# A change to a kernel

A Trainium2 kernel in raw Bass. Each change is traced through the code before it is run; then its result is given, and at the end why.

## The inputs

The reference program's inputs, by name, type and shape:

~~~text
x: float32 [32, 256, 512]
ctx_512: float32 [32, 256, 256]
L0_xattn_Wq: float32 [512, 512]
L0_xattn_bq: float32 [512]
L0_xattn_Wk: float32 [256, 512]
L0_xattn_bk: float32 [512]
L0_xattn_Wv: float32 [256, 512]
L0_xattn_bv: float32 [512]
L0_xattn_gamma: float32 [512]
L0_xattn_beta: float32 [512]
L1_xattn_Wq: float32 [512, 512]
L1_xattn_bq: float32 [512]
L1_xattn_Wk: float32 [256, 512]
L1_xattn_bk: float32 [512]
L1_xattn_Wv: float32 [256, 512]
L1_xattn_bv: float32 [512]
L1_xattn_Wo: float32 [512, 512]
L1_xattn_bo: float32 [512]
~~~

## The kernel

This version passes the check below. Parts that the changes do not touch are left out, as marked.

~~~python
from contextlib import ExitStack
import concourse.bass as bass
from concourse import mybir
F32 = mybir.dt.float32
F32R = mybir.dt.float32r
ALU = mybir.AluOpType
ACT = mybir.ActivationFunctionType
AX_X = mybir.AxisListType.X
P = 128
BANKS = 8
LOWEST = -3.4028235e38
EPS = 1e-6
FRONT = {"xT", "cT", "rb", "y", "s0", "rs", "wc", "pr"}
def tiles(name, n):
    return [(name, k) for k in range(n)]
STEADY = (tiles("xT", 4) + tiles("cT", 2) + tiles("y", 2) + tiles("nT", 4) + tiles("rb", 1) + tiles("s0", 2)
          + tiles("y1", 2) + [("wc", 0), ("rs", 0), ("wc", 1)] + tiles("s1", 2) + tiles("pr", 2) + tiles("pt", 2)
          + [("pr", 2), ("pc", 0), ("pr", 3), ("pc", 1)] + tiles("out", 4))
# ... lines 19 to 26 stand in the diff
        if t[0] in ("rb", "rs"):
            bank[t] = (turn + (3 if t[0] == "rb" else 4)) % BANKS
        else:
            bank[t] = turn % BANKS
            turn += 1
    bank.update(zip(PREP0 + PREP1A + PREP1B + PREP1C, PREP_BANKS))
    return bank
BANK = place_banks()
def front_only(order):
    return [t for t in order if t[0] in FRONT]
def insert_after(order, tile, extra):
    at = order.index(tile) + 1
    return order[:at] + extra + order[at:]
# ... lines 40 to 49 stand in the diff
        self.pairs, self.known, self.j = pairs, known, j
        self.front = j is not None or known < pairs
        self.back = j is not None or known > 0
        self.parity = known % 2
        self.before_last, self.last = j is None and known == pairs - 1, j is None and known == pairs
    def times(self, per, plus):
        return self.known * per + plus if self.j is None else self.j * (2 * per) + (self.known * per + plus)
    def loads(self):
        n = 16 * (self.known // 2 + 1)
        return n if self.j is None else self.j * 16 + n
    def next_loads(self):
        n = 16 * ((self.known + 1) // 2 + 1)
        return n if self.j is None else self.j * 16 + n
    @property
    def more(self):
        return self.j is not None or self.known < self.pairs - 1
    def fill(self, tile):
        b = BANK[tile]
        def upto(order, end):
            return sum(1 for t in order[:end] if BANK[t] == b)
        if self.j is None and self.known == 0:
            return upto(FIRST, FIRST.index(tile) + 1)
        first, steady = upto(FIRST, len(FIRST)), upto(STEADY, len(STEADY))
        if self.last:
            before = first + (self.known - 2) * steady + upto(BEFORE_LAST, len(BEFORE_LAST))
            return before + upto(LAST, LAST.index(tile) + 1)
        return self.times(steady, first - steady + upto(STEADY, STEADY.index(tile) + 1))
def two_cross_attentions(nc, x, ctx, wq0, bq0, wk0, bk0, wv0, bv0, gamma, beta,
                         wq1, bq1, wk1, bk1, wv1, bv1, wo1, bo1, out):
    S, T, D = x.shape
    M, C = ctx.shape[1:]
    PAIRS = S // 2
    KD, KC = D // P, C // P
    J = 2 * T // P
# ... lines 84 to 89 left out
    with ExitStack() as whole:
        def sb(name, shape, dt=F32, scope=whole):
            return scope.enter_context(nc.sbuf_tensor(name, shape, dt))
        def pair(name, shape, scope=whole):
            return sb(name + "_hi", shape, F32R, scope), sb(name + "_lo", shape, F32R, scope)
        def sem(name):
            return whole.enter_context(nc.semaphore(name))
        psum = [whole.enter_context(nc.psum_tensor(f"bank{b}", [P, 512], F32)) for b in range(BANKS)]
        ident = sb("ident", [P, P])
        ones_r = sb("ones_r", [P, P], F32R)
        terms = [sb("terms0", [P, KD + KC + 1]), sb("terms1", [P, KD + KC + 1])]
        ccol = [t[:, KD:KD + KC + 1] for t in terms]
        gamma_col, bv1_col = sb("gamma_col", [P, KD]), sb("bv1_col", [P, KD])
        gscale = sb("gscale", [P, KD])
# ... lines 104 to 108 left out
        WVO = pair("wvo", [P, KC, D])
# ... lines 110 to 112 left out
        beta_b = sb("beta_b", [P, D])
# ... lines 114 to 120 left out
        N = sb("n", [P, J, D])
        prod = [sb("prod0", [P, D]), sb("prod1", [P, D])]
        bias2 = sb("bias2", [P, D])
# ... lines 124 to 126 left out
        CT_even, CN_even = pair("cT_even", [P, KC, J * P]), pair("cn_even", [P, J, C])
        with ExitStack() as stage0:
            wq0_sb = sb("wq0_sb", [P, KD, D], scope=stage0)
# ... lines 130 to 135 stand in the diff
        WC = pair("wc", [P, 2, KC, T])
        CT, CN = [CT_even, CT_odd], [CN_even, CN_odd]
        with ExitStack() as stage1:
            wq1_sb = sb("wq1_sb", [P, KD, D], scope=stage1)
            wqT1 = sb("wqT1", [P, KD, D], scope=stage1)
            wk1_sb = sb("wk1_sb", [P, KC, D], scope=stage1)
            wkT1 = sb("wkT1", [P, KD, C], scope=stage1)
            wv1_sb = sb("wv1_sb", [P, KC, D], scope=stage1)
            wvT1 = sb("wvT1", [P, KD, C], scope=stage1)
            wo1_sb = sb("wo1_sb", [P, KD, D], scope=stage1)
            bo1_b = sb("bo1_b", [P, D], scope=stage1)
            bq0_b = sb("bq0_b", [P, D], scope=stage1)
            bk0_b = sb("bk0_b", [P, D], scope=stage1)
            bq1_b = sb("bq1_b", [P, D], scope=stage1)
            bk1_b = sb("bk1_b", [P, D], scope=stage1)
            betaq = sb("betaq", [P, KD], scope=stage1)
            dots = [sb(f"dots{n}", [P, KD + KC + 1], scope=stage1) for n in range(2)]
# ... lines 153 to 155 left out
        PC = pair("pc", [P, 2, KC, T])
# ... lines 157 to 165 left out
        filled = [sem(f"filled{b}") for b in range(BANKS)]
        emptied = [sem(f"emptied{b}") for b in range(BANKS)]
        x_loaded = [sem("x_even_loaded"), sem("x_odd_loaded")]
        ctx_loaded = sem("ctx_loaded")
        last_stored = sem("last_stored")
        ROWS = 4
        rows_in_or_stored = sem("rows_in_or_stored")
        wq0_loaded = [sem(f"wq0_block{k}_loaded") for k in range(KD)]
        loaded = {n: sem(f"{n}_loaded") for n in
                  ("wk0", "wv0", "rows0", "rows1", "cols", "wq1", "wk1", "wv1", "wo1")}
# ... lines 176 to 181 stand in the diff
        cn_lo, w_lo_added = sem("cn_lo_ready"), sem("w_lo_added")
        r0_ready, r0s_ready, exp0_ready = sem("r0_ready"), sem("r0s_ready"), sem("exp0_ready")
        xprod_ready, r1s_ready = sem("xprod_ready"), sem("r1s_ready")
        neg0_ready, rinv0_ready = sem("neg0_ready"), sem("rinv0_ready")
        bias_ready, x_biased = sem("bias_ready"), sem("x_biased")
        stats_ready, mv_ready = sem("stats_ready"), sem("mv_ready")
        var_ready, rstd_ready, n_ready = sem("var_ready"), sem("rstd_ready"), sem("n_ready")
        prod_ready, r1_ready = sem("prod_ready"), sem("r1_ready")
        negmx1_ready, neg1_ready, rinv1_ready = sem("negmx1_ready"), sem("neg1_ready"), sem("rinv1_ready")
        scaled_ready, resid_ready = sem("scaled_ready"), sem("resid_ready")
        block = whole.enter_context(nc.Block())
        def at(tile):
            return psum[BANK[tile]]
        def wait_filled(eng, it, name, k=0):
            eng.wait_ge(filled[BANK[name, k]], it.fill((name, k)))
        def wait_emptied(eng, it, name, k=0):
            eng.wait_ge(emptied[BANK[name, k]], it.fill((name, k)))
        before_last = Iteration(PAIRS, PAIRS - 1)
# ... lines 200 to 211 left out
        def _(sp):
# ... lines 213 to 220 left out
            for k in range(KD):
                sp.dma_start(wq0_sb[:, k, :], wq0[k * P:(k + 1) * P, :]).then_inc(wq0_loaded[k], 16)
            sp.dma_start(wk0_sb[:], wk0.rearrange("(k p) e -> p k e", p=P)).then_inc(loaded["wk0"], 16)
            for t, v in ((bq0_b, bq0), (bk0_b, bk0)):
                sp.dma_start(t[:], v.partition_broadcast(P)).then_inc(loaded["rows0"], 16)
            sp.dma_start(XN[0][:], rows_of(x_rows, 0)).then_inc(x_loaded[0], 16)
            sp.dma_start(ctxn[:], rows_of(ctx_rows, 0)).then_inc(ctx_loaded, 16)
            sp.dma_start(wv0_sb[:], wv0.rearrange("(k p) e -> p k e", p=P)).then_inc(loaded["wv0"], 16)
            for t, v in ((bv0_b, bv0), (gamma_b, gamma), (beta_b, beta), (bo1_b, bo1)):
                sp.dma_start(t[:], v.partition_broadcast(P)).then_inc(rows_in_or_stored, 16)
            sp.dma_start(wq1_sb[:], wq1.rearrange("(k p) e -> p k e", p=P)).then_inc(loaded["wq1"], 16)
            for t, v in ((bq1_b, bq1), (bk1_b, bk1)):
                sp.dma_start(t[:], v.partition_broadcast(P)).then_inc(loaded["rows1"], 16)
            with nc.allow_non_contiguous_dma("two vectors, one element per partition"):
                for t, v in ((gamma_col, gamma), (bv1_col, bv1)):
# ... lines 236 to 242 stand in the diff
                    cT_filled = known_early(it, it.fill(("cT", KC - 1)))
                    cn_cut = known_early(it, it.times(1, 1))
                if it.back and not it.last:
                    finished = known_early(it, it.times(J * P, -J * P))
                    n_made = known_early(it, it.times(J, 0))
                    out_made = [known_early(it, it.fill(("out", j))) for j in range(J)]
                if it.more:
                    if it.back:
# ... lines 251 to 256 stand in the diff
                if it.back and not it.before_last and not it.last:
                    for j in range(J):
                        sp.wait_ge(emptied[BANK["out", j]], out_made[j])
                    sp.dma_start(rows_of(out_rows, finished), R[:]).then_inc(rows_in_or_stored, 16)
                if it.last:
                    for j in range(J):
                        wait_emptied(sp, *((it, "late", j) if j in LATE else (before_last, "out", j)))
                    sp.dma_start(rows_of(out_rows, (PAIRS - 2) * J * P), R[:]).then_inc(rows_in_or_stored, 16)
                    for j in range(J):
                        wait_emptied(sp, it, "out", j)
                        start = ((PAIRS - 1) * J + j) * P
                        sp.dma_start(out_rows[start:start + P, :], residual_of(it)[:, j, :]).then_inc(last_stored, 16)
            run(sp, iteration)
            sp.wait_ge(rows_in_or_stored, 16 * (ROWS + PAIRS - 1))
            sp.wait_ge(last_stored, 16 * J)
        @block.tensor
        def _(pe):
            def begin(it, name, k=0):
                n = it.fill((name, k))
                if it.j is not None or n > 1:
                    pe.wait_ge(emptied[BANK[name, k]], n - 1)
                return at((name, k))
            def end(mm, name, k=0):
                mm.then_inc(filled[BANK[name, k]], 1)
            def passes(w, m):
                return ((w[0], m[0]), (w[0], m[1]), (w[1], m[0]))
            def product(dst, terms, last=True, first=True):
                for n, (w, m) in enumerate(terms):
                    mm = pe.matmul(dst, w, m, start=first and n == 0, stop=last and n == len(terms) - 1)
                return mm
            def transposes(it, name, k, blocks):
                dst = begin(it, name, k)
# ... lines 289 to 291 left out
            def weight_products(it, L, wqT, wkT):
                for k in range(KD):
                    g, h = divmod(k, 2)
                    if h == 0:
                        dst = begin(it, f"wqk{L}", g)
# ... lines 297 to 314 left out
            def prepare0(it):
# ... lines 316 to 325 left out
                pe.wait_ge(u_ready, 1)
                spread(it, "u0", terms[0])
            def prepare1a(it):
                pe.wait_ge(loaded["wq1"], 16)
                for e in range(KD):
                    transposes(it, "wqT1", e, [wq1_sb[:, k, e * P:(e + 1) * P] for k in range(KD)])
                transpose_kv(it, "wkT1", wk1_sb, loaded["wk1"])
# ... lines 333 to 339 stand in the diff
                spread(it, "u1", terms[1])
                for g in range(2):
                    wait_emptied(pe, it, "wvT1", g)
                pe.wait_ge(loaded["wo1"], 16)
                for c in range(KC):
# ... lines 345 to 354 stand in the diff
                for k in range(KD):
                    transposes(it, "xT", k, [xn[:, j, k * P:(k + 1) * P] for j in range(J)])
# ... lines 357 to 363 left out
            def project(it, name, source, wqk, src):
                dst = [begin(it, name, c) for c in range(KC)]
# ... lines 366 to 373 left out
            def spread_r0(it):
                pe.wait_ge(r0s_ready, it.times(1, 1))
                spread(it, "rb", r0s)
            def scores0(it):
# ... lines 378 to 382 left out
                for b in range(2):
                    dst = begin(it, "s0", b)
# ... lines 385 to 393 left out
            def scores1(it):
# ... lines 395 to 397 left out
                for b in range(2):
                    dst = begin(it, "s1", b)
# ... lines 400 to 407 left out
            def weigh(it, name, b, cn, probs):
                dst = begin(it, name, b)
# ... lines 410 to 421 left out
            def row_sums(it):
                pe.wait_ge(w_lo_added, it.times(1, 1))
                dst = begin(it, "rs")
# ... lines 425 to 429 left out
            def apply(it, name, j, source, left, right):
                b, tt = divmod(j, RT)
                if tt == 0:
                    wait_emptied(pe, before_last if name == "late" else it, source, b)
                dst = begin(it, name, j)
                terms = []
                for ct in range(KC):
                    terms += passes([h[:, b, ct, tt * P:(tt + 1) * P] for h in left], [h[:, ct, :] for h in right])
                end(product(dst[:], terms), name, j)
            def iteration(it):
                begin_it = it.j is None and it.known == 0
                if begin_it:
                    prepare0(it)
                if it.front:
                    transpose_inputs(it)
                    project(it, "y", "xT", WQK[0], XT)
                if begin_it:
# ... lines 447 to 452 stand in the diff
                if begin_it:
                    prepare1b(it)
                if it.back:
                    project(it, "y1", "nT", WQK[1], NT)
                if it.last:
                    apply(it, "late", 2, "pc", PC, WVO)
                if it.front:
# ... lines 460 to 489 left out
        def _(act):
            def round_bank(it, name, k, dst, bias=None):
                wait_filled(act, it, name, k)
                if bias is not None:
                    i = act.activation(dst, at((name, k))[:], ACT.Identity, bias=bias)
                else:
                    i = act.activation(dst, at((name, k))[:], ACT.Copy)
                i.then_inc(hi[name] if name in hi else prep_hi, 1)
            def copy_bank(it, name, k, dst):
                wait_filled(act, it, name, k)
                act.activation(dst, at((name, k))[:], ACT.Copy).then_inc(emptied[BANK[name, k]], 1)
            def two(t, g):
                return t[:, 2 * g:2 * g + 2, :].rearrange("p k c -> p (k c)")
            def round_weights(it, L, k, scale):
                g, h = divmod(k, 2)
                wait_filled(act, it, f"wqk{L}", g)
                act.activation(WQK[L][0][:, k, :], at((f"wqk{L}", g))[:, h * C:(h + 1) * C], ACT.Copy,
                               scale=scale).then_inc(prep_hi, 1)
            def prepare0(it):
# ... lines 509 to 514 left out
                act.wait_ge(c_ready, 1)
# ... lines 516 to 520 left out
            def prepare1b(it):
                for g in range(2):
                    copy_bank(it, "wvT1", g, two(wvT1, g))
                act.wait_ge(gscale_ready, 1)
                for k in range(KD):
                    round_weights(it, 1, k, gscale[:, k:k + 1])
# ... lines 527 to 538 stand in the diff
                        if mt == 0:
                            act.wait_ge(neg0_ready, it.times(2, b + 1))
# ... lines 541 to 546 stand in the diff
                        q = b * RM + mt
                        act.activation(W[0][:, b, mt, :], probs0(b, mt), ACT.Copy,
                                       scale=rinv0[:, q:q + 1]).then_inc(hi["w"], 1)
            def softmax1(it):
                for b in range(2):
# ... lines 552 to 556 left out
                    e.then_inc(emptied[BANK["s1", b]], 1)
            def bias_of_rows(it, j):
                wait_emptied(act, it, "rs")
                act.activation(bias[j], bv0_b[:], ACT.Copy, scale=rs[:, j:j + 1]).then_inc(bias_ready, 1)
            def row_terms(it, blocks, back):
                for j in blocks:
                    act.wait_ge(prod_ready, it.times(J, j + 1 - back * J))
                    act.activation(prod[j % 2][:], prod[j % 2][:], ACT.Copy,
# ... lines 565 to 570 stand in the diff
                    act.wait_ge(xprod_ready, it.times(J, j + 1))
                    act.activation(xprod[:, j, :], xprod[:, j, :], ACT.Copy,
                                   accum_out=r0[:, j:j + 1]).then_inc(r0_ready, 1)
                act.wait_ge(r0_ready, it.times(J, 2 * J))
                act.activation(r0s[:], r0[:], ACT.Identity, bias=ccol[0][:, KC:KC + 1]).then_inc(r0s_ready, 1)
            def halves(t, b):
                return t[:, b].rearrange("p k t -> p (k t)")
            def iteration(it):
                begin_it = it.j is None and it.known == 0
                if begin_it:
                    prepare0(it)
                if it.front:
                    for k in range(KD):
                        round_bank(it, "xT", k, XT[0][:, k, :])
                    for c in range(KC):
                        round_bank(it, "cT", c, CT[it.parity][0][:, c, :])
                    act.wait_ge(ctx_loaded, it.times(16, 16))
# ... lines 588 to 594 stand in the diff
                    for c in range(KC):
                        round_bank(it, "y", c, Y[0][:, c, :], bias=ccol[0][:, c:c + 1])
                if begin_it:
                    prepare1a(it)
# ... lines 599 to 616 stand in the diff
                    for j in range(2, J):
# ... lines 618 to 626 stand in the diff
                    for b in range(2):
# ... lines 628 to 634 stand in the diff
        def _(dve):
            counted = {"prep": 0, "dots": 0}
            def low(it, name, k, dst, high, bias=None, per=0, back=0):
                dve.wait_ge(hi[name], it.times(per, k + 1 - back * per))
                src = at((name, k))[:]
                if bias is not None:
                    i = dve.scalar_tensor_tensor(dst, src, bias, high.bitcast(F32), ALU.add, ALU.subtract)
                else:
                    i = dve.tensor_tensor(dst, src, high.bitcast(F32), ALU.subtract)
                i.then_inc(emptied[BANK[name, k]], 1)
            def low_weights(it, name, k, parts, bank_parts, scales):
                counted["prep"] += len(parts)
                dve.wait_ge(prep_hi, counted["prep"])
                for (high, lo), src, scale in zip(parts, bank_parts, scales):
                    i = dve.scalar_tensor_tensor(lo, src, scale, high.bitcast(F32), ALU.mult, ALU.subtract)
                i.then_inc(emptied[BANK[name, k]], 1)
            def low_wqk(it, L, scale_of):
                for g in range(KD // 2):
                    bank = at((f"wqk{L}", g))
                    low_weights(it, f"wqk{L}", g, [[h[:, 2 * g + n, :] for h in WQK[L]] for n in range(2)],
                                [bank[:, n * C:(n + 1) * C] for n in range(2)],
                                [scale_of(2 * g + n) for n in range(2)])
            def dot(dst, a, b):
                n = counted["dots"]
                counted["dots"] += 1
                if n >= J:
                    dve.wait_ge(dots_ready, n - J + 1)
                i = dve.tensor_tensor_reduce(N[:, n % J, :], a, b, 1.0, 0.0, ALU.mult, ALU.add, dst)
                i.then_inc(dots_ready, 1)
            def dots_done():
                dve.wait_ge(dots_ready, counted["dots"])
            def wq_bk(L, wq, bk):
                for k in range(KD):
                    dot(dots[L][:, k:k + 1], wq[:, k, :], bk[:])
            def wk_bq(L, wk, bq, bk):
                for c in range(KC):
                    dot(dots[L][:, KD + c:KD + c + 1], wk[:, c, :], bq[:])
                dot(dots[L][:, KD + KC:], bk[:], bq[:])
                dots_done()
                dve.tensor_scalar(ccol[L], dots[L][:, KD:], SCALE, None, ALU.mult).then_inc(c_ready, 1)
            def prepare0(it):
                for e in (1, 3):
                    wait_filled(dve, it, "wqT0", e)
                    dve.tensor_copy(wqT0[:, e, :], at(("wqT0", e))[:]).then_inc(emptied[BANK["wqT0", e]], 1)
                wait_filled(dve, it, "wkT0", 1)
                dve.tensor_copy(wkT0[:, 2:4, :].rearrange("p k c -> p (k c)"), at(("wkT0", 1))[:])\
                   .then_inc(emptied[BANK["wkT0", 1]], 1)
                dve.wait_ge(loaded["rows0"], 16 * 2)
                dve.wait_ge(loaded["wk0"], 16)
                wk_bq(0, wk0_sb, bq0_b, bk0_b)
                for k in range(KD):
                    dve.wait_ge(wq0_loaded[k], 16)
                wq_bk(0, wq0_sb, bk0_b)
                dots_done()
                dve.tensor_scalar(terms[0][:, :KD], dots[0][:, :KD], SCALE, None, ALU.mult).then_inc(u_ready, 1)
                low_wqk(it, 0, lambda k: SCALE)
            def prepare1a(it):
                dve.wait_ge(loaded["cols"], 16 * 2)
                dve.tensor_scalar(gscale[:], gamma_col[:], SCALE, None, ALU.mult).then_inc(gscale_ready, 1)
                dve.wait_ge(rows_in_or_stored, 16 * ROWS)
                dve.tensor_tensor(bo1_b[:], bo1_b[:], beta_b[:], ALU.add).then_inc(beta_added, 1)
            def cut_v0(it):
                dve.wait_ge(wv0_hi, 1)
                dve.tensor_tensor(WV0[1][:], wv0_sb[:], WV0[0][:].bitcast(F32), ALU.subtract).then_inc(wv0_ready, 1)
# ... lines 699 to 718 stand in the diff
                wk_bq(1, wk1_sb, bq1_b, bk1_b)
            def finish_beta(it):
                dve.wait_ge(beta_added, 1)
# ... lines 722 to 730 stand in the diff
                for j in range(J):
                    if j:
                        dve.wait_ge(r0_ready, j)
                    dve.tensor_tensor_reduce(RB[:], XN[0][:, j, :], u_b[0][:], 1.0, 0.0, ALU.mult,
                                             ALU.add, r0[:, j:j + 1]).then_inc(r0_ready, 1)
                dve.wait_ge(r0_ready, J)
                dve.tensor_scalar(r0s[:], r0[:], ccol[0][:, KC:KC + 1], None, ALU.add).then_inc(r0s_ready, 1)
# ... lines 738 to 773 left out
            def output(it, j, name="out", pair_of=None):
                wait_filled(dve, it, name, j)
                dve.wait_ge(resid_ready, (pair_of or it).times(J, j + 1 - J))
                r = residual_of(pair_of or it)
                dve.scalar_tensor_tensor(r[:, j, :], at((name, j))[:], rinv1[:, j:j + 1], r[:, j, :],
                                         ALU.mult, ALU.add).then_inc(emptied[BANK[name, j]], 1)
            def norm_and_output(it):
                xn = XN[it.parity]
                def add(j):
# ... lines 783 to 812 left out
                if it.back:
                    wait_emptied(dve, it, "s1", 1)
                    if it.last:
                        wait_emptied(dve, it, "late", 3)
# ... lines 817 to 824 left out
                if it.front:
                    if it.back:
                        wait_filled(dve, it, "nT", KD - 1)
# ... lines 828 to 837 left out
                if it.before_last:
                    normalise(2)
                    normalise(3)
                if it.back:
                    dve.wait_ge(rinv1_ready, it.times(1, 0))
# ... lines 843 to 855 stand in the diff
                    normalise(2)
                    normalise(3)
                if it.back and not it.before_last:
                    output(it, 3)
            def halves(t, b):
                return t[:, b].rearrange("p k t -> p (k t)")
            def iteration(it):
                begin_it = it.j is None and it.known == 0
                if begin_it:
                    prepare0(it)
                if it.front:
# ... lines 867 to 870 left out
                    if begin_it:
                        first_row_terms0()
                    for c in range(KC):
                        low(it, "y", c, Y[1][:, c, :], Y[0][:, c, :], bias=ccol[0][:, c:c + 1], per=KC)
                if begin_it:
                    prepare1a(it)
                    cut_v0(it)
# ... lines 878 to 891 stand in the diff
                if it.front:
                    wait_filled(dve, it, "rs")
                    for j in range(J):
                        q = slice(j * P, (j + 1) * P)
# ... lines 896 to 906 stand in the diff
                    maxima1(it)
                if it.last:
# ... lines 909 to 915 stand in the diff
            pool.memset(ones_r[:].bitcast(F32), 1.0).then_inc(consts_ready, 1)
            pool.memset(ident[:], 0.0).then_inc(ident_ready, 1)
# ... lines 918 to 921 left out
            pool.wait_ge(consts_ready, 2)
            def cut_ctx(it):
# ... lines 924 to 938 stand in the diff
                q = slice(b * RT, (b + 1) * RT)
                pool.tensor_tensor(rstd[:, q], var_eps[:, q], minus_half[:, q], ALU.pow).then_inc(rstd_ready, 1)
            def row_products(it, blocks, back):
                for j in blocks:
                    pool.wait_ge(n_ready, it.times(J, max(j, blocks[-1]) + 1 - back * J))
                    if j >= 2:
                        pool.wait_ge(r1_ready, it.times(J, j - 1 - back * J))
                    pool.tensor_tensor(prod[j % 2][:], N[:, j, :], u_b[1][:], ALU.mult).then_inc(prod_ready, 1)
# ... lines 947 to 954 left out
            def add_w_lo(it):
                wait_emptied(pool, it, "s0", 1)
                pool.tensor_tensor(w_lo_sum.rearrange("p (b t) -> p b t", b=2), W[1][:, :, 0, :].bitcast(F32),
                                   W[1][:, :, 1, :].bitcast(F32), ALU.add).then_inc(w_lo_added, 1)
            def add_bias(it):
                xn = XN[it.parity]
                for j in range(J):
                    pool.wait_ge(bias_ready, it.times(J, j + 1))
                    pool.tensor_tensor(xn[:, j, :], bias[j], xn[:, j, :], ALU.add).then_inc(x_biased, 1)
            def scale_n(it):
                if not it.last:
                    pool.wait_ge(rows_in_or_stored, it.times(16, 16 * (ROWS - 1)))
                r = residual_of(it)
                for j in range(J):
                    pool.wait_ge(n_ready, it.times(J, j + 1 - J))
                    pool.tensor_tensor(r[:, j, :], N[:, j, :], gamma_b[:], ALU.mult).then_inc(scaled_ready, 1)
            def add_beta(it, blocks):
                r = residual_of(it)
                for j in blocks:
# ... lines 974 to 983 stand in the diff
                    next_column_products(it)
                if it.front:
# ... lines 986 to 1003 stand in the diff
                    wait_emptied(pool, it, "bo1")
                else:
# ... lines 1006 to 1025 left out
~~~

## The check

Each version is built for the chip and then run in the instruction-level simulator with its race detector on. The run must end, and the outputs must be finite and agree with the reference within bounds. A version can fail by a data race, a semaphore race, a deadlock, NaN or inf, wrong values, a read of memory that it has not written, or a refusal by the build. The simulator fills memory that was never written with NaN and refuses most reads of bytes that still belong to an earlier tile.

## Change 1, to the kernel above

~~~diff
--- before.py
+++ after.py
@@ -19,8 +19,8 @@
 PREP0 = tiles("wqT0", 4) + tiles("wkT0", 2) + tiles("wqk0", 2) + tiles("u0", 1)
 PREP1A = tiles("wqT1", 4) + tiles("wkT1", 2)
 PREP1B = tiles("wvT1", 2) + tiles("wqk1", 2) + tiles("q1", 1)
-PREP1C = [("u1", 0), ("wvo", 0), ("bo1", 0), ("wvo", 1)]
-PREP_BANKS = (7, 0, 1, 2, 3, 4, 5, 6, 7) + (0, 1, 2, 3, 4, 5) + (6, 7, 2, 3, 6) + (3, 6, 4, 7)
+PREP1C = [("u1", 0), ("wvo", 0), ("wvo", 1), ("bo1", 0)]
+PREP_BANKS = (7, 0, 1, 2, 3, 4, 5, 6, 7) + (0, 1, 2, 3, 4, 5) + (6, 7, 2, 3, 6) + (3, 6, 7, 4)
 def place_banks():
     bank, turn = {}, 0
     for t in STEADY:
@@ -40,10 +40,11 @@
 FIRST = insert_after(insert_after(insert_after(front_only(STEADY), ("y", 1), PREP1A), ("s0", 1), PREP1B),
                      ("pr", 3), PREP1C)
 FIRST = PREP0 + FIRST
-LATE = (2, 3)
-BANK["late", 2], BANK["late", 3] = 0, 1
+LATE = (1, 2, 3)
+BANK["late", 1], BANK["late", 2], BANK["late", 3] = 5, 0, 1
 BEFORE_LAST = [t for t in STEADY if t[0] != "out" or t[1] not in LATE]
-LAST = insert_after([t for t in STEADY if t[0] not in FRONT], ("y1", 1), [("late", 2)])
+LAST = insert_after([t for t in STEADY if t[0] not in FRONT], ("nT", 3), [("late", 1)])
+LAST = insert_after(LAST, ("y1", 1), [("late", 2)])
 LAST = insert_after(LAST, ("s1", 1), [("late", 3)])
 class Iteration:
     def __init__(self, pairs, known, j=None):
@@ -130,6 +131,7 @@
             wk0_sb = sb("wk0_sb", [P, KC, D], scope=stage0)
             wv0_sb = sb("wv0_sb", [P, KC, D], scope=stage0)
             wqT0 = sb("wqT0", [P, KD, D], scope=stage0)
+            bvwo = wq0_sb
             wkT0 = sb("wkT0", [P, KD, C], scope=stage0)
         CT_odd, CN_odd = pair("cT_odd", [P, KC, J * P]), pair("cn_odd", [P, J, C])
         W = pair("w", [P, 2, RM, T])
@@ -176,6 +178,7 @@
         ident_ready, consts_ready, zeroed = sem("ident_ready"), sem("consts_ready"), sem("zeroed")
         wv0_hi, wv0_ready, gscale_ready = sem("wv0_rounded"), sem("wv0_ready"), sem("gscale_ready")
         dots_ready, u_ready, c_ready = sem("dots_ready"), sem("u_ready"), sem("c_ready")
+        betaq_products, betaq_ready = sem("betaq_products"), sem("betaq_ready")
         bvwo_ready, beta_added = sem("bvwo_ready"), sem("beta_added_to_bo")
         prep_hi = sem("prep_hi")
         hi = {n: sem(f"{n}_hi_ready") for n in ("xT", "cT", "cn", "y", "w", "wc", "nT", "y1", "pt", "pc")}
@@ -236,7 +239,6 @@
                     sp.dma_start(t[:], by_partition(v)).then_inc(loaded["cols"], 16)
             sp.dma_start(wk1_sb[:], wk1.rearrange("(k p) e -> p k e", p=P)).then_inc(loaded["wk1"], 16)
             sp.dma_start(wv1_sb[:], wv1.rearrange("(k p) e -> p k e", p=P)).then_inc(loaded["wv1"], 16)
-            sp.dma_start(wo1_sb[:], wo1.rearrange("(k p) e -> p k e", p=P)).then_inc(loaded["wo1"], 16)
             def iteration(it):
                 if it.more:
                     upcoming = known_early(it, it.times(J * P, J * P))
@@ -251,6 +253,8 @@
                         sp.wait_ge(n_ready, n_made)
                     sp.dma_start(XN[1 - it.parity][:], rows_of(x_rows, upcoming))\
                         .then_inc(x_loaded[1 - it.parity], 16)
+                    if not it.back:
+                        sp.dma_start(wo1_sb[:], wo1.rearrange("(k p) e -> p k e", p=P)).then_inc(loaded["wo1"], 16)
                     sp.wait_ge(filled[BANK["cT", KC - 1]], cT_filled)
                     sp.wait_ge(cn_lo, cn_cut)
                     sp.dma_start(ctxn[:], rows_of(ctx_rows, upcoming)).then_inc(ctx_loaded, 16)
@@ -333,7 +337,7 @@
             def prepare1b(it):
                 transpose_kv(it, "wvT1", wv1_sb, loaded["wv1"])
                 weight_products(it, 1, wqT1, wkT1)
-                pe.wait_ge(dots_ready, (KD + KC + 1) + KD)
+                pe.wait_ge(betaq_ready, KD)
                 spread(it, "q1", betaq)
             def prepare1c(it):
                 pe.wait_ge(u_ready, 2)
@@ -345,10 +349,9 @@
                     dst = begin(it, "wvo", c)
                     end(product(dst[:], [(wvT1[:, h, c * P:(c + 1) * P], wo1_sb[:, h, :])
                                          for h in range(KD)]), "wvo", c)
-                    if c == 0:
-                        pe.wait_ge(bvwo_ready, 3)
-                        dst = begin(it, "bo1")
-                        end(product(dst[:], [(ones_r[:].bitcast(F32), wq1_sb[:, 0, :])]), "bo1")
+                pe.wait_ge(bvwo_ready, KD + 2)
+                dst = begin(it, "bo1")
+                end(product(dst[:], [(ones_r[:].bitcast(F32), bvwo[:, 0, :])]), "bo1")
             def transpose_inputs(it):
                 xn = XN[it.parity]
                 pe.wait_ge(x_loaded[it.parity], it.loads())
@@ -447,6 +450,8 @@
                     prepare1a(it)
                 if it.back:
                     transpose_n(it)
+                if it.last:
+                    apply(it, "late", 1, "pc", PC, WVO)
                 if it.front:
                     spread_r0(it)
                     scores0(it)
@@ -527,12 +532,30 @@
             def cut_v0(it):
                 act.wait_ge(loaded["wv0"], 16)
                 act.activation(WV0[0][:], wv0_sb[:], ACT.Copy).then_inc(wv0_hi, 1)
-            def prepare1c(it):
+            def beta_terms(it, blocks):
+                for e in blocks:
+                    act.wait_ge(betaq_products, e + 1)
+                    act.activation(N[:, e, :], N[:, e, :], ACT.Copy,
+                                   accum_out=betaq[:, e:e + 1]).then_inc(betaq_ready, 1)
+            def bv_wo(it):
+                act.wait_ge(loaded["wo1"], 16)
+                act.wait_ge(loaded["cols"], 16 * 2)
+                act.wait_ge(u_ready, 1)
+                for h in range(KD):
+                    act.activation(bvwo[:, h, :], wo1_sb[:, h, :], ACT.Copy,
+                                   scale=bv1_col[:, h:h + 1]).then_inc(bvwo_ready, 1)
+            def finish_first(it):
+                for b in range(2):
+                    round_bank(it, "wc", b, halves(WC[0], b))
+                for j in range(J):
+                    bias_of_rows(it, j)
+                next_row_terms0(it)
                 copy_bank(it, "u1", 0, u_b[1][:])
-                act.wait_ge(c_ready, 2)
-                for c in range(KC):
-                    round_bank(it, "wvo", c, WVO[0][:, c, :])
-            def softmax0(it):
+                bv_wo(it)
+                round_bank(it, "wvo", 0, WVO[0][:, 0, :])
+                row_terms(it, (0, 1), 0)
+                round_bank(it, "wvo", 1, WVO[0][:, 1, :])
+            def exponentials0(it):
                 for b in range(2):
                     for mt in range(RM):
                         q = b * RM + mt
@@ -541,6 +564,7 @@
                         e = act.activation(probs0(b, mt), E0[:, b, mt, :], ACT.Exp, scale=-1.0,
                                            bias=neg0[:, q:q + 1], accum_out=sum0[:, q:q + 1])
                     e.then_inc(exp0_ready, 1)
+            def weights0(it):
                 for b in range(2):
                     act.wait_ge(rinv0_ready, it.times(2, b + 1))
                     for mt in range(RM):
@@ -565,6 +589,7 @@
                                    accum_out=r1[:, j:j + 1]).then_inc(r1_ready, 1)
             def shifted_row_terms(it):
                 act.wait_ge(r1_ready, it.times(J, 0))
+                act.wait_ge(c_ready, 2)
                 act.activation(r1s[:], r1[:], ACT.Identity, bias=ccol[1][:, KC:KC + 1]).then_inc(r1s_ready, 1)
             def next_row_terms0(it):
                 for j in range(J):
@@ -588,7 +613,7 @@
                     act.activation(CN[it.parity][0][:], ctxn[:], ACT.Copy).then_inc(hi["cn"], 1)
                     if begin_it:
                         cut_v0(it)
-                if it.back:
+                if it.back and not it.last:
                     row_terms(it, (2, 3), 1)
                     shifted_row_terms(it)
                 if it.front:
@@ -599,18 +624,25 @@
                 if it.back:
                     for k in range(KD):
                         round_bank(it, "nT", k, NT[0][:, k, :])
+                if it.last:
+                    row_terms(it, range(J), 1)
+                    shifted_row_terms(it)
                 if it.front:
                     copy_bank(it, "rb", 0, RB[:])
-                if it.front:
-                    softmax0(it)
-                if begin_it:
+                if begin_it:
+                    beta_terms(it, (0, 1))
+                if it.front:
+                    exponentials0(it)
+                    weights0(it)
+                if begin_it:
+                    beta_terms(it, (2, 3))
                     prepare1b(it)
+                    act.wait_ge(rows_in_or_stored, 16 * ROWS)
+                    finish_first(it)
                 if it.back:
                     for c in range(KC):
                         round_bank(it, "y1", c, Y1[0][:, c, :], bias=ccol[1][:, c:c + 1])
-                if it.front:
-                    if begin_it:
-                        act.wait_ge(rows_in_or_stored, 16 * ROWS)
+                if it.front and not begin_it:
                     for b in range(2):
                         round_bank(it, "wc", b, halves(WC[0], b))
                         bias_of_rows(it, b)
@@ -618,9 +650,6 @@
                         bias_of_rows(it, j)
                 if it.back:
                     softmax1(it)
-                if begin_it:
-                    next_row_terms0(it)
-                    prepare1c(it)
                 if it.back:
                     for b in range(2):
                         round_bank(it, "pt", b, halves(PT[0], b))
@@ -628,7 +657,7 @@
                         round_bank(it, "pc", b, halves(PC[0], b))
                 if it.more and it.back:
                     next_row_terms0(it)
-                if it.front:
+                if it.front and it.back and not it.before_last:
                     row_terms(it, (0, 1), 0)
             run(act, iteration)
         @block.vector
@@ -699,20 +728,16 @@
             def row_terms1(it):
                 dve.wait_ge(loaded["wq1"], 16)
                 dve.wait_ge(loaded["rows1"], 16 * 2)
+                dve.wait_ge(betaq_ready, KD)
                 wq_bk(1, wq1_sb, bk1_b)
                 dots_done()
                 dve.wait_ge(gscale_ready, 1)
                 dve.tensor_tensor(terms[1][:, :KD], dots[1][:, :KD], gscale[:], ALU.mult).then_inc(u_ready, 1)
+            def prepare1b(it):
+                low_wqk(it, 1, lambda k: gscale[:, k:k + 1])
+            def add_betaq(it):
                 wait_filled(dve, it, "q1")
                 dve.tensor_tensor(bq1_b[:], at(("q1", 0))[:], bq1_b[:], ALU.add).then_inc(emptied[BANK["q1", 0]], 1)
-            def beta_wq1(it):
-                dve.wait_ge(rows_in_or_stored, 16 * ROWS)
-                for e in range(KD):
-                    wait_emptied(dve, it, "wqT1", e)
-                    dot(betaq[:, e:e + 1], wqT1[:, e, :], beta_b[:])
-                dots_done()
-            def prepare1b(it):
-                low_wqk(it, 1, lambda k: gscale[:, k:k + 1])
             def column_terms1(it):
                 wait_emptied(dve, it, "q1")
                 dve.wait_ge(loaded["wk1"], 16)
@@ -722,9 +747,8 @@
                 wait_filled(dve, it, "bo1")
                 dve.tensor_tensor(beta_b[:], at(("bo1", 0))[:], bo1_b[:], ALU.add)\
                    .then_inc(emptied[BANK["bo1", 0]], 1)
-            def prepare1c(it):
-                for c in range(KC):
-                    low_weights(it, "wvo", c, [[h[:, c, :] for h in WVO]], [at(("wvo", c))[:]], [1.0])
+            def low_wvo(it, c):
+                low_weights(it, "wvo", c, [[h[:, c, :] for h in WVO]], [at(("wvo", c))[:]], [1.0])
             def first_row_terms0():
                 dve.wait_ge(x_loaded[0], 16)
                 wait_emptied(dve, Iteration(PAIRS, 0), "u0")
@@ -843,13 +867,12 @@
                     output(it, 0)
                     if it.front and not it.before_last:
                         dve.wait_ge(stats_ready, it.times(J, J))
-                    output(it, 1)
+                    if not it.before_last:
+                        output(it, 1)
                 if it.front and not it.before_last:
                     if not it.back:
                         dve.wait_ge(stats_ready, it.times(J, J))
                     aggregate(1)
-                    if not it.back:
-                        finish_beta(it)
                 if it.back and not it.before_last:
                     output(it, 2)
                 if it.front and not it.before_last:
@@ -878,14 +901,16 @@
                 if it.back:
                     for k in range(KD):
                         low(it, "nT", k, NT[1][:, k, :], NT[0][:, k, :], per=KD, back=1)
+                if it.last:
+                    output(it, 1, "late", before_last)
                 if it.front:
                     maxima0(it)
-                if begin_it:
-                    beta_wq1(it)
-                if it.front:
                     normalise0(it)
                 if begin_it:
                     row_terms1(it)
+                    prepare1b(it)
+                    add_betaq(it)
+                    low(it, "wc", 0, halves(WC[1], 0), halves(WC[0], 0), per=2)
                 if it.back:
                     for c in range(KC):
                         low(it, "y1", c, Y1[1][:, c, :], Y1[0][:, c, :], bias=ccol[1][:, c:c + 1], per=KC, back=1)
@@ -896,11 +921,8 @@
                         i = dve.tensor_tensor_reduce(halves(E0, 0)[:, q], at(("rs", 0))[:, q], ident[:], 1.0, 0.0,
                                                      ALU.mult, ALU.add, rs[:, j:j + 1])
                     i.then_inc(emptied[BANK["rs", 0]], 1)
-                    for b in range(2):
+                    for b in range(1 if begin_it else 0, 2):
                         low(it, "wc", b, halves(WC[1], b), halves(WC[0], b), per=2)
-                if begin_it:
-                    prepare1b(it)
-                    column_terms1(it)
                 if it.last:
                     output(it, 2, "late", before_last)
                 if it.back:
@@ -909,7 +931,10 @@
                     output(it, 3, "late", before_last)
                 norm_and_output(it)
                 if begin_it:
-                    prepare1c(it)
+                    low_wvo(it, 0)
+                    column_terms1(it)
+                    low_wvo(it, 1)
+                    finish_beta(it)
             run(dve, iteration)
         @block.gpsimd
         def _(pool):
@@ -924,15 +949,16 @@
                 pool.wait_ge(hi["cn"], it.times(1, 1))
                 pool.tensor_tensor(CN[it.parity][1][:], ctxn[:], CN[it.parity][0][:].bitcast(F32), ALU.subtract)\
                     .then_inc(cn_lo, 1)
-            def bv_wo():
-                pool.wait_ge(loaded["wo1"], 16)
-                pool.wait_ge(loaded["cols"], 16 * 2)
-                pool.wait_ge(u_ready, 2)
-                pool.tensor_tensor(wq1_sb[:], wo1_sb[:], bv1_col[:].unsqueeze(2).to_broadcast([P, KD, D]), ALU.mult)\
-                    .then_inc(bvwo_ready, 1)
+            def beta_products():
+                pool.wait_ge(rows_in_or_stored, 16 * ROWS)
+                pool.wait_ge(dots_ready, KD + KC + 1)
+                for e in range(KD):
+                    wait_emptied(pool, Iteration(PAIRS, 0), "wqT1", e)
+                    pool.tensor_tensor(N[:, e, :], wqT1[:, e, :], beta_b[:], ALU.mult).then_inc(betaq_products, 1)
+            def bv_wo_sums():
                 for half in (2, 1):
-                    pool.wait_ge(bvwo_ready, 3 - half)
-                    pool.tensor_tensor(wq1_sb[:, 0:half, :], wq1_sb[:, 0:half, :], wq1_sb[:, half:2 * half, :],
+                    pool.wait_ge(bvwo_ready, KD + 2 - half)
+                    pool.tensor_tensor(bvwo[:, 0:half, :], bvwo[:, 0:half, :], bvwo[:, half:2 * half, :],
                                        ALU.add).then_inc(bvwo_ready, 1)
             def rstd_of(it, b):
                 pool.wait_ge(var_ready, it.times(2, b + 1))
@@ -974,10 +1000,15 @@
                     pool.wait_ge(scaled_ready, it.times(J, j + 1 - J))
                     pool.tensor_tensor(r[:, j, :], r[:, j, :], beta_b[:], ALU.add).then_inc(resid_ready, 1)
             def iteration(it):
-                if it.back:
-                    row_products(it, (2, 3), 1)
+                begin_it = it.j is None and it.known == 0
+                if it.back:
+                    row_products(it, range(J) if it.last else (2, 3), 1)
+                if begin_it:
+                    pool.wait_ge(r0s_ready, 1)
                 if it.front:
                     cut_ctx(it)
+                if begin_it:
+                    beta_products()
                 if it.back:
                     scale_n(it)
                 if it.more:
@@ -986,18 +1017,16 @@
                     add_w_lo(it)
                 if it.back:
                     add_beta(it, range(J))
-                if it.j is None and it.known == 0:
-                    bv_wo()
                 if it.front:
                     add_bias(it)
                     rstd_of(it, 0)
-                    if it.before_last:
-                        rstd_of(it, 1)
-                    if it.j is None and it.known == 0:
+                    if begin_it:
                         wait_emptied(pool, it, "u1")
-                    row_products(it, (0, 1), 0)
                     if not it.before_last:
-                        rstd_of(it, 1)
+                        row_products(it, (0, 1), 0)
+                    rstd_of(it, 1)
+                if begin_it:
+                    bv_wo_sums()
             def guarded(it):
                 if it.j is None and it.known == 0:
                     iteration(it)
~~~

### Trace

1. The hunks, in order.
 - PREP1C puts `wvo 1` before `bo1`; the banks stay wvo1 at 7 and bo1 at 4.
 - LATE gains block 1, on bank 5, placed after `nT 3` in LAST.
 - `bvwo` aliases `wq0_sb`. `betaq_products` and `betaq_ready` are new semaphores.
 - SP loads `wo1_sb` after the second x load.
 - PE: q1 waits on `betaq_ready`; bo1 waits on `bvwo_ready` at KD + 2 and reads `bvwo`; `late 1` is added.
 - ACT: `beta_terms`, `bv_wo` and `finish_first` are new, and row terms move in the last trip.
 - DVE: `beta_wq1` is removed, `prepare1b` moves earlier, and `column_terms1`, `low_wvo` and `finish_beta` now follow `norm_and_output`.
 - Pool: `beta_products` and `bv_wo_sums` are new, and row products move in the last trip.

2. Banks. Running `place_banks` gives nT 0-3, rb 7, s0 4,5, y1 6,7, wc0 0, rs 5, wc1 1, s1 2,3, pr0,1 4,5, pt 6,7, pr2 0, pc0 1, pr3 2, pc1 3, out 4-7. Does `late 1` on bank 5 collide? In LAST, bank 5 holds late 1 and then out 1. `begin` waits for `emptied[5]` at n-1, and BEFORE_LAST drops out 1, so the previous fill is pr 1 of the before-last trip. PE calls late 1 after `transpose_n` and before y1, which matches LAST. DVE empties it in `output(it, 1, "late", before_last)`. The count is consistent.

3. Does `apply(..., 1, "pc", ...)` lack a pc wait? `divmod(1, 2)` gives tt=1, so it has no wait of its own. Block 0 of the before-last trip has tt=0 and waits for pc 0 earlier on the same queue. PC is rewritten only after pc of the last trip is filled, and PE issues that later. This closes.

4. Last-trip row products: `blocks[-1]` of `range(4)` is 3, so j=0 waits for n_ready at 4·known. j=2 waits for r1_ready at 4·known-3, which ACT supplies after block 0. ACT waits for prod_ready at 4·known-3 for block 0, so there is no cycle. The counts for blocks 0 and 1 are the same numbers formerly reached at the end of the before-last trip.

5. First-trip deadlock. ACT `beta_terms(0,1)` needs Pool products 1 and 2. Pool needs r0s_ready 1 (DVE, before y), cn (ACT, earlier), 64 on the rows semaphore (SP, before its loop), dots_ready 7 and the wqT1 copies (ACT `prepare1a`, earlier). DVE `row_terms1` needs betaq_ready 4, which comes after `weights0`. That in turn needs `normalise0`, which precedes `row_terms1`. PE bo1 needs bvwo_ready 6: ACT gives 4 and Pool gives 2. Pool's additions follow `rstd_of(it, 1)`, which needs var_ready from DVE, and DVE reaches that before `low_wvo`. No cycle appears.

6. `bvwo` lies over wq0_sb. Its DVE readers are the `wq_bk(0)` dots, and ACT waits for u_ready 1. PE's transposes precede u0, and ACT runs far behind them. The tile is `[P, KD, D]`, matching wo1_sb. This closes.

7. N as scratch. Pool's `beta_products` writes `N[:, e, :]` after dots_ready 7, that is after dots 0..6. ACT rewrites each block in place and raises betaq_ready. DVE waits for 4 before dots 7..10. This early use is ordered.

8. The moved `column_terms1` calls `wk_bq(1, ...)`, which makes KC + 1 = 3 dots. Each writes `tensor_tensor_reduce(N[:, n % J, :], ...)`. The counter is 7 after `prepare0` and 11 after `wq_bk(1)`, so the new dots are n=11, 12, 13 and write N slots 3, 0, 1. Formerly these ran before `norm_and_output`. Now `norm_and_output` comes first, and in the first trip it runs `normalise(2)` and `normalise(3)` at its end. What does N hold by then? Pool's `row_products` and `scale_n` read `N[:, j, :]` after n_ready, so N holds the normalised rows of pair 0, still needed by the next trip. Does any line keep the dots out of it? `dot` is unchanged, and no other scratch is named.

9. Order around that overwrite. After `normalise(3)`, DVE does `low_wvo(it, 0)`, which waits for prep_hi from ACT's wvo 0 rounding. It then waits for q1's emptied count (its own older increment), for `loaded["wk1"]`, and, in dot 11, for dots_ready at 11-4+1 = 8. None of these follows from n_ready reaching 4. Dot 11 therefore writes N slot 3 with no semaphore behind the `normalise(3)` write. The kernel does guard same-engine rewrites: `dot` waits for the dot four before, and `first_row_terms0` waits for r0_ready before reusing RB. The Trainium skill (VectorE page) states that the DRAIN is not a data-visibility fence and that a same-engine dependence needs a semaphore or an intervening op. Its measured case is read-after-write; here it is write after write, with one wvo op between.

10. Slots 0 and 1: Pool reads them in `row_products(it, (0, 1), 0)` and then issues `rstd_of(it, 1)`, which DVE waits on before normalising block 2. That orders them only if Pool's later completion implies the earlier one. The skill's GPSIMD page warns that consecutive Pool instructions are no barrier between cores.

11. Readers in the next trip. PE reaches cT 0 on bank 4, where `begin` waits for bo1 emptied, and DVE does that in `finish_beta` after the dots. Pool waits for bo1 emptied too. So `transpose_n`, `row_products (2, 3)` and `scale_n` read blocks 0, 1 and 3 holding weight-times-bias products instead of normalised rows. Even without a race report, pair 0's second attention and residual are finite but wrong.

12. Weighing. The bank, late-block and deadlock questions close. The overwrite of N is certain on every schedule. It shows first as an unordered rewrite of slot 3 behind `normalise(3)`, which the race detector should report during the run. If the detector accepts same-engine order, wrong values follow at the comparison. The forecast is a data race, with wrong values as the near alternative.

Verdict before the run: it fails with a data race (chance of passing: 4 in 100).

### Result

The version failed with a data race.

~~~text
RaceCondition: Single-core race (core 0)
WRITE(n) without proper synchronization with prior op WRITE(n) which is DVE instruction #101, but this WRITE is only synchronized with DVE instructions through #99.
Prior Instruction I-2316 : DVE TensorScalarPtr wait:S[rstd_ready]>=2 out=[dt.float32@n_set+1536:[[2048, 128], [1, 512]]] in=[dt.float32@x_even_set+1536:[[2048, 128], [1, 512]], dt.float32@mv_set+6:[[8, 128], [1, 1]], dt.float32@rstd_set+3:[[4, 128], [1, 1]]] op0=AluOpType.subtract reverse0=False op1=AluOpType.mult reverse1=False apply_transpose=False is_tensor_scalar_addr=False is_scalar_tensor_tensor=False is_tensor_tensor_scan=False negate_second_output=False  update:S[n_ready]++1
Current Instruction I-2322 : DVE TENSOR_TENSOR_REDUCE wait:S[dots_ready]>=8 out=[dt.float32@n_set+1536:[[2048, 128], [1, 512]], dt.float32@dots1_set+4:[[7, 128], [1, 1]]] in=[dt.float32@wk1_sb_set:[[1024, 128], [1, 512]], dt.float32@bq1_b_set:[[512, 128], [1, 512]], 0, 1] isa_opcode=174 verify=True op_name=TENSOR_TENSOR_REDUCE rd1_en=True subdim=0 shape=CustomDveShape.TTSS imm2=0.0 row=1 perf_max=0 stateful=False 
~~~

## Trying a fix

Steps 8 and 9 found it: `I-2322` is dot 11 on `n_set+1536`, slot 3, waiting only for `dots_ready` 8. `I-2316`, DVE #101, is `normalise(3)`; synchronisation reaches #99. Since N must survive, the dots and `dots_done` belong before `norm_and_output`; a wait alone would keep the overwrite.

~~~diff
--- before.py
+++ after.py
@@ -924,4 +924,6 @@
                     for b in range(1 if begin_it else 0, 2):
                         low(it, "wc", b, halves(WC[1], b), halves(WC[0], b), per=2)
+                    if begin_it:
+                        column_terms1(it)
                 if it.last:
                     output(it, 2, "late", before_last)
@@ -933,5 +935,4 @@
                 if begin_it:
                     low_wvo(it, 0)
-                    column_terms1(it)
                     low_wvo(it, 1)
                     finish_beta(it)
~~~

Dots 11 to 13 now use N after dots 7 to 10, and `dots_done` waits for 14 before any normalised row is written. The `q1` count and the `wk1` load do not depend on later work, so no cycle is added; `c_ready` 2 only comes earlier in program order. The late blocks, the `betaq` path and `bvwo` stay as changed. The main risk is a second fault in later trips, which the early stop hid. Chance of passing: 84 in 100.

The patched version passed the check.

The run confirms that, with the three dots ahead of `norm_and_output`, the check reports neither a race nor wrong values; it was the simulator's run, and the patched version was not run on a chip. The patch cures the fault: `N` is scratch only until `dots_done`. It gives up one move of the change, since the first trip's normalisation again follows `column_terms1`. No other printed place needs the same mend.

## Why change 1 failed

The rule is in `dot` and in the readers of `N`: a rewrite must be ordered behind the previous write of the same bytes, and the normalised rows must stay until `transpose_n`, `row_products` and `scale_n` have read them. Before the change, `column_terms1` ran first, and its `dots_done()` closed the dots before the rows were written.

A chip would be harmed even with the two writes in order: PE reaches `transpose_n` only after `bo1` is emptied, so it reads products with a bias in blocks 0, 1 and 3.

The trace in hindsight. The forecast was right, by the real cause. Steps 8 and 9 decided it. Recounted against the code, one detail is false: step 11 calls all three overwritten blocks weight-times-bias products, but dot 13 multiplies `bk` by `bq`, so block 1 holds bias-times-bias products. The conclusion is unchanged. The result settles step 12's question whether the detector accepts same-engine order for this pair: it does not. Step 10 leaves slots 0 and 1 open. The GPSIMD page has each core start the next Pool instruction only after its share of the last, so `rstd_ready` from all cores, with both operands starting at the same partition, also covers the earlier `row_products` reads. The wrong values of step 11 are a second effect of the same lines; no run reached them, and the patched version lacks them.

To carry over. When a block that borrows a live buffer as scratch is moved past the code that fills that buffer, recount its rotating index and check both the wait behind the last write and who still reads those slots.
